# A change to a kernel

A Trainium2 kernel in raw Bass. Each change is traced through the code before it is run; then its result is given, and at the end why.

## The inputs

From the reference program:

~~~python
kernel_name = 'mk_prb_d1_jaxref_r8_58dbd1'
_drawn_inputs = setup_inputs
def setup_inputs(seed: int=0):
    np.random.seed(seed)
    _w = jnp.asarray
    def _L0_attn_setup():
        import jax, jax.numpy as jnp
        import numpy as np
        import math
        H = 16
        EPS = 1e-05
        key = jax.random.key(seed)
        ks = jax.random.split(key, 4)
        B, T, D = (2, 256, 128)
        s = 1.0 / math.sqrt(D)
        return {'x': jax.random.normal(ks[0], (B, T, D), dtype=jnp.float32), 'ln_g': jnp.ones((D,), jnp.float32), 'ln_b': jnp.zeros((D,), jnp.float32), 'Wq': jax.random.normal(ks[1], (D, D), jnp.float32) * s, 'bq': jnp.zeros((D,), jnp.float32), 'Wk': jax.random.normal(ks[2], (D, D), jnp.float32) * s, 'bk': jnp.zeros((D,), jnp.float32), 'Wv': jax.random.normal(ks[3], (D, D), jnp.float32) * s, 'bv': jnp.zeros((D,), jnp.float32)}
    _L0_attn_in = _L0_attn_setup()
    def _L0_ffn_setup():
        import jax, jax.numpy as jnp
        import numpy as np
        B, S, DIM = (2, 256, 128)
        HID = 256
        E, NSH, TOPK = (8, 2, 2)
        def _ffn(x, w1, w2, w3):
            return jax.nn.silu(x @ w1.T) * (x @ w3.T) @ w2.T
        key = jax.random.key(seed)
        ks = jax.random.split(key, 8)
        sc = 0.02
        return {'x': jax.random.normal(ks[0], (B, S, DIM), jnp.float32), 'router_w': jax.random.normal(ks[1], (E, DIM), jnp.float32) * sc, 'expert_bias': jnp.zeros((E,), jnp.float32), 'w1': jax.random.normal(ks[2], (E, HID, DIM), jnp.float32) * sc, 'w3': jax.random.normal(ks[3], (E, HID, DIM), jnp.float32) * sc, 'w2': jax.random.normal(ks[4], (E, DIM, HID), jnp.float32) * sc, 'sw1': jax.random.normal(ks[5], (NSH, HID, DIM), jnp.float32) * sc, 'sw3': jax.random.normal(ks[6], (NSH, HID, DIM), jnp.float32) * sc, 'sw2': jax.random.normal(ks[7], (NSH, DIM, HID), jnp.float32) * sc}
    _L0_ffn_in = _L0_ffn_setup()
    _d = {'L0_attn_x': _L0_attn_in['x'], 'L0_attn_ln_g': _L0_attn_in['ln_g'], 'L0_attn_ln_b': _L0_attn_in['ln_b'], 'L0_attn_Wq': _L0_attn_in['Wq'], 'L0_attn_bq': _L0_attn_in['bq'], 'L0_attn_Wk': _L0_attn_in['Wk'], 'L0_attn_bk': _L0_attn_in['bk'], 'L0_attn_Wv': _L0_attn_in['Wv'], 'L0_attn_bv': _L0_attn_in['bv'], 'L0_ffn_router_w': _L0_ffn_in['router_w'], 'L0_ffn_expert_bias': _L0_ffn_in['expert_bias'], 'L0_ffn_w1': _L0_ffn_in['w1'], 'L0_ffn_w3': _L0_ffn_in['w3'], 'L0_ffn_w2': _L0_ffn_in['w2'], 'L0_ffn_sw1': _L0_ffn_in['sw1'], 'L0_ffn_sw3': _L0_ffn_in['sw3'], 'L0_ffn_sw2': _L0_ffn_in['sw2']}
    _x0 = _d['L0_attn_x']
    _d['L0_attn_x'] = jax.random.normal(jax.random.fold_in(jax.random.key(seed), 1), (16, 512, 128), dtype=_x0.dtype)
    del _x0
    return _d
def setup_inputs(seed=0):
    import zlib
    import numpy as np
    out = dict(_drawn_inputs(seed))
    spreads = {'L0_attn_ln_g': (1.0, 0.6),
     'L0_attn_ln_b': (0.0, 0.391),
     'L0_attn_bq': (0.0, 2.0),
     'L0_attn_bk': (0.0, 2.0),
     'L0_attn_bv': (0.0, 0.401),
     'L0_ffn_expert_bias': (0.0, 0.8)}
    factors = {'L0_ffn_router_w': 8.0,
     'L0_ffn_w1': 8.0,
     'L0_ffn_w3': 8.0,
     'L0_ffn_w2': 8.0,
     'L0_ffn_sw1': 4.926,
     'L0_ffn_sw3': 4.899,
     'L0_ffn_sw2': 4.91}
    for name, (base, spread) in spreads.items():
        noise = np.random.default_rng([zlib.crc32(name.encode()), seed]).standard_normal(out[name].shape)
        drawn = base * np.exp(spread * noise) if base else spread * noise
        out[name] = jnp.asarray(drawn.astype(out[name].dtype))
    for name, factor in factors.items():
        out[name] = (out[name] * factor).astype(out[name].dtype)
    return out
~~~

## The kernel

This version passes the check below. Parts that the changes do not touch are left out, as marked.

~~~python
from contextlib import ExitStack
import concourse.bass as bass
from concourse import mybir
F32 = mybir.dt.float32
F32R = mybir.dt.float32r
U32 = mybir.dt.uint32
ALU = mybir.AluOpType
ACT = mybir.ActivationFunctionType
AX_X = mybir.AxisListType.X
P = 128
EPS = 1e-5
TERMS = 4
GROUP = 4
HI_SLOTS_Q = (0, 1)
LO_SLOT_Q = 2
HI_SLOTS_K = (0, 2)
LO_SLOT_K = 1
SHIFT_SLOT = 3
PROBS_RING = 4
TOP_K = 2
BANKS = 3
FAR_BELOW = -3.0e38
def prenorm_attention_moe(nc, x, vecs, wqkv, experts, router, router_bias, rank, tile_no, tri, ident_in, out):
    B, T, D = x.shape
    E = router.shape[1]
    NE = experts.shape[1]
    HID = experts.shape[2] // 3
    NB = T // P
    TB = B * NB
    HC = HID // P
    HEADS = 16
    DH = D // HEADS
    GROUPS = HEADS // GROUP
    SCALE = float(DH) ** -0.5
# ... lines 35 to 46 stand in the diff
            return outer.enter_context(nc.sbuf_tensor(name, shape, dt))
        ident = keep("ident", [P, P], F32)
        xn = keep("xn", [P, TB, D], F32)
        r2 = keep("r2", [P, TB], F32)
# ... lines 51 to 56 stand in the diff
        routed_block(nc, env)
        attention_block(nc, env)
def attention_block(nc, env):
    vecs, wqkv, out = (env[k] for k in ("vecs", "wqkv", "out"))
    B, T, D, NB, NE, HID, DH, HEADS, GROUPS, ROWS, G_ALL, SCALE = (
        env[k] for k in ("B", "T", "D", "NB", "NE", "HID", "DH", "HEADS", "GROUPS", "ROWS", "G_ALL", "SCALE"))
    routed_dram, base_dram, ident, xn_all, r2_all, picks, slots = (
        env[k] for k in ("routed_dram", "base_dram", "ident", "xn", "r2", "picks", "slots"))
    LAST_PREP = B - 2
    with ExitStack() as ctx:
        def sb(name, shape, dt):
            return ctx.enter_context(nc.sbuf_tensor(name, shape, dt))
        def sem(name):
            return ctx.enter_context(nc.semaphore(name))
# ... lines 71 to 75 left out
        xn = sb("xn_tile", [P, 2, NB, D], F32)
        xa = sb("xa", [P, NB, D], F32)
        r2 = sb("r2_tile", [P, NB], F32)
        slot = sb("slot_tile", [P, TOP_K, NB], U32)
        pick = sb("pick_tile", [P, TOP_K, NB], F32)
        routed = sb("routed", [P, TOP_K, NB, D], F32)
        base = sb("base", [P, 2, NB, D], F32)
        total = sb("total", [P, 2, NB, D], F32)
# ... lines 84 to 103 left out
        ps_out = ctx.enter_context(nc.psum_tensor("ps_out", [P, T], F32))
        ps_misc = ctx.enter_context(nc.psum_tensor("ps_misc", [P, T], F32))
# ... lines 106 to 133 left out
        TOTAL = TOP_K + 3
# ... lines 135 to 494 left out
        def _(dve):
# ... lines 496 to 510 left out
            def round_terms(kind, n, par):
                dve.wait_ge(misc_emptied, use_of(kind, n) + 1)
                src = {"q": qT, "k": kT}[kind]
                if kind == "q":
                    dst = q_terms[:, par, HI_SLOTS_Q[0]:HI_SLOTS_Q[1] + 1, :]
                else:
                    dst = k_terms[:, par, HI_SLOTS_K[0]:HI_SLOTS_K[1] + 1:2, :]
# ... lines 518 to 527 left out
            def finish_output(use, G, g, par, b_before=None):
# ... lines 529 to 536 left out
                dst = attn[:, par, :, g * GROUP * DH:(g + 1) * GROUP * DH].rearrange("p n (j d) -> p n j d", d=DH)
# ... lines 538 to 571 left out
            batches(dve, body)
            finish_output(misc_before(B - 1, GROUPS - 1) + 1, G_ALL - 1, GROUPS - 1, (B - 1) % 2)
def route_block(nc, env):
# ... lines 575 to 582 stand in the diff
    ROW = P // CHUNK
    with ExitStack() as ctx:
        def sb(name, shape, dt=F32):
            return ctx.enter_context(nc.sbuf_tensor(name, shape, dt))
        def sem(name):
# ... lines 588 to 615 stand in the diff
        cleared = sem("r_cleared")
        bn_done = sem("bn_done")
        moments_ready = sem("moments_ready")
# ... lines 619 to 621 left out
        xnT_ready = sem("xnT_ready")
        logitsT_done = sem("logitsT_done")
        logitsT_read = sem("logitsT_read")
# ... lines 625 to 638 stand in the diff
                sp.dma_start(xn[:, n * NB:(n + 1) * NB, :],
                             x[n].rearrange("(n p) d -> p n d", p=P)).then_inc(x_loaded[n], 16)
                if n == 1:
                    sp.dma_start(ident[:, :], ident_in).then_inc(params, 16)
                    sp.dma_start(w_router[:, :], router).then_inc(params, 16)
                    sp.dma_start(bias8[:, :], router_bias.partition_broadcast(P)).then_inc(params, 16)
                    sp.dma_start(rank8[:, :], rank.partition_broadcast(P)).then_inc(params, 16)
# ... lines 646 to 655 stand in the diff
            pool.memset(minus_half[:, :], -0.5).then_inc(consts, 1)
            pool.memset(zeros[:, :, :], 0.0).then_inc(consts, 1)
            pool.wait_ge(consts, 1)
            for c in range(CHUNKS):
# ... lines 660 to 663 left out
                pool.tensor_tensor(r2[:, t], coef[:, 5, t], minus_half[:, :], ALU.pow).then_inc(coef_step, 1)
        @block.tensor
        def _(pe):
            def logits(c):
# ... lines 668 to 682 left out
            for n in range(B):
                for part in normed:
                    pe.wait_ge(part, (n + 1) * NB // 2)
                if n >= 2:
                    pe.wait_ge(xnT_ready, n - 1)
                for t in range(NB):
                    mm = pe.transpose(ps_turn[:, n % 2, t * P:(t + 1) * P], xn[:, n * NB + t, :], ident[:, :])
                mm.then_inc(turned, 1)
# ... lines 691 to 702 stand in the diff
                act.wait_ge(coef_step, n // CHUNK * COEF + 3)
                for t in range(n * NB + NB // 2, (n + 1) * NB):
                    act.activation(xn[:, t, :], xn[:, t, :], ACT.Identity, bias=coef[:, 2, t:t + 1],
                                   scale=coef[:, 1, t:t + 1]).then_inc(normed[1], 1)
            def read_turned(n):
                act.wait_ge(turned, n + 1)
                if n >= 2 * CHUNK:
                    act.wait_ge(logitsT_done, n // CHUNK - 1)
                act.activation(xnT[:, n // CHUNK % 2, n % CHUNK, :], ps_turn[:, n % 2, :],
                               ACT.Copy).then_inc(xnT_ready, 1)
            for n in range(B + 1):
                if n < B:
# ... lines 715 to 725 stand in the diff
            def statistics(n):
                dve.wait_ge(x_loaded[n], 16)
                if n >= 2:
                    dve.wait_ge(moments_ready, (n - 1) * NB)
                for t in range(NB):
                    dve.bn_stats(bn[:, n % 2, t, :], xn[:, n * NB + t, :]).then_inc(bn_done, 1)
# ... lines 732 to 742 left out
            def coefficients(c):
                mean, var, ve, r, bias, vr, vrr, ve2 = parts(c)
                done = c * COEF
# ... lines 746 to 764 left out
            def read_logits(c):
                dve.wait_ge(logits_done, c + 1)
                src = ps_logits[:, :].rearrange("p (t j r) -> p j t r", t=NB, j=CHUNK)[:, :, :, 0:E]
                dst = logits_all[:, c * CB:(c + 1) * CB, :].rearrange("p (j t) e -> p j t e", j=CHUNK)
                bias = bias8[:, :].rearrange("p (o u e) -> p o u e", o=1, u=1).broadcast_to([P, CHUNK, NB, E])
                dve.tensor_tensor(dst, src, bias, ALU.add).then_inc(logits_read, 1)
            for c in range(CHUNKS + 2):
                for j in range(CHUNK):
# ... lines 773 to 776 left out
                    if 1 <= c <= CHUNKS:
# ... lines 778 to 780 left out
                        if j:
                            normalise(n - CHUNK)
                    if c >= 2 and j == 2:
                        read_logitsT(c - 2)
                    if c >= 2 and j == 3:
# ... lines 786 to 880 stand in the diff
    U = per_round * HC
    R = RING // U
    LAG = 4
    SPLIT = 2
    D_LAG = LAG // U
    W_RING = 4 if by_tile else 1
    assert LAG % U == 0 and RING % U == 0 and SPLIT <= U and (not by_tile or R == W_RING)
    with ExitStack() as ctx:
        def sb(label, shape, dt):
            return ctx.enter_context(nc.sbuf_tensor(f"{name}_{label}", shape, dt))
        def sem(label):
            return ctx.enter_context(nc.semaphore(f"{name}_{label}"))
        def ps(label, shape):
            return ctx.enter_context(nc.psum_tensor(f"{name}_{label}", shape, F32))
        w_raw = sb("w_raw", [P, 2, per_round, 3 * HID], F32)
        w = sb("w", [P, W_RING, 2, per_round, 3 * HID], F32R)
        xt = sb("xt", [P, 2, NB, D], F32)
# ... lines 898 to 901 left out
        p_hi = sb("p_hi", [P, RING, T], F32R)
        p_lo = sb("p_lo", [P, RING, T], F32R)
        res = sb("res", [P, 2, NB, D], F32)
        yT = sb("yT", [P, T], F32)
# ... lines 906 to 912 stand in the diff
        w_hi_ready = sem("w_hi_ready")
        w_lo_ready = sem("w_lo_ready")
        xt_loaded = [sem("xt_loaded0"), sem("xt_loaded1")]
# ... lines 916 to 926 left out
        yT_ready = sem("yT_ready")
        y_turned = sem("y_turned")
        y_ready = sem("y_ready")
        y_stored = [sem("y_stored0"), sem("y_stored1")]
        scattered = sem("scattered")
# ... lines 932 to 940 stand in the diff
                body(n, n % R)
        def exists(n):
            return not isinstance(n, int) or 0 <= n < rounds
        def later(n, k):
            return not isinstance(n, int) or n >= k
        def times(n, q, ring):
            return n // ring + 1 if isinstance(n, int) else (n - q % ring) // ring + 1
# ... lines 948 to 956 stand in the diff
                sp.dma_start(res[:, q % 2], residual(n)).then_inc(res_loaded[q % 2], 16)
            def load_weights(n, q):
                if later(n, 2):
                    sp.wait_ge(w_lo_ready, n - 1)
                e = sp.value_load(tile_expert[0:1, bass.ds(n, 1)], min_val=0, max_val=E - 1)
                sp.dma_start(w_raw[:, q % 2, 0], experts[:, bass.ds(e, 1), :].rearrange("p o c -> p (o c)")
                             ).then_inc(w_loaded[q % 2], 16)
            if not by_tile:
                sp.dma_start(w_raw[:, 0], experts[:, E:NE, :]).then_inc(w_loaded[0], 16)
# ... lines 966 to 973 stand in the diff
                    load_weights(n + 2, (q + 2) % R)
# ... lines 975 to 980 stand in the diff
        def _(pool):
            def split_weights(n, q):
                pool.wait_ge(w_hi_ready, n + 1)
                pool.tensor_tensor(w[:, q % W_RING, 1], w_raw[:, q % 2], w[:, q % W_RING, 0].bitcast(F32),
                                   ALU.subtract).then_inc(w_lo_ready, 1)
            if by_tile:
                def body(n, q):
                    if exists(n + 1):
                        split_weights(n + 1, (q + 1) % R)
# ... lines 990 to 996 stand in the diff
                pe.wait_ge(xt_loaded[q % 2], times(n, q, 2) * 16)
                if later(n, 1):
# ... lines 999 to 1002 left out
            def turn_out(n):
                pe.wait_ge(yT_ready, n + 1)
# ... lines 1005 to 1009 left out
            def up(n, q, u):
# ... lines 1011 to 1018 left out
                for third, bank, ready in ((0, ps_h1[:, u % 2, :], h1_ready), (1, ps_h3[:, u % 2, :], h3_ready)):
# ... lines 1020 to 1023 left out
                    pe.matmul(bank, w_hi, x_hi[:, q % 2, :], start=True, stop=False)
                    pe.matmul(bank, w_hi, x_lo[:, q % 2, :], start=False, stop=False)
                    pe.matmul(bank, w_lo, x_hi[:, q % 2, :], start=False, stop=True).then_inc(ready, 1)
# ... lines 1027 to 1037 stand in the diff
            def body(n, q):
                for u in range(U):
                    if exists(n):
                        up(n, q, u)
                    if u == 0 and exists(n + 1):
                        turn_in(n + 1, (q + 1) % R)
                    if u == U - 1 and exists(n - 1 - D_LAG):
# ... lines 1045 to 1050 stand in the diff
            def round_x(n, q):
                act.wait_ge(x_turned, n + 1)
                if later(n, 2):
                    act.wait_ge(h3_ready, (n - 1) * U)
                act.activation(x_hi[:, q % 2, :], ps_in[:, :], ACT.Copy).then_inc(x_hi_ready, 1)
            def round_weights(n, q):
                act.wait_ge(w_loaded[q % 2], times(n, q, 2) * 16)
                if later(n, W_RING):
                    act.wait_ge(down_done, (n - (W_RING - 1)) * U)
                act.activation(w[:, q % W_RING, 0], w_raw[:, q % 2], ACT.Copy).then_inc(w_hi_ready, 1)
            def silu(n, q, u):
                N = n * U + u
                act.wait_ge(h1_ready, N + 1)
                if not (isinstance(N, int) and N < RING):
                    act.wait_ge(prod_ready, N - (RING - 1))
                act.activation(gate[:, (q * U + u) % RING, :], ps_h1[:, u % 2, :], ACT.Silu).then_inc(gate_ready, 1)
            def round_product(N, r):
                act.wait_ge(prod_ready, N + 1)
                if not (isinstance(N, int) and N < RING):
                    act.wait_ge(down_done, N - (RING - 1))
                act.activation(p_hi[:, r, :], prod[:, r, :], ACT.Copy).then_inc(p_hi_ready, 1)
            def read_y(n, q):
# ... lines 1073 to 1088 stand in the diff
                        round_product(N, (q * U + u - SPLIT) % RING)
# ... lines 1090 to 1095 stand in the diff
                dve.wait_ge(x_hi_ready, n + 1)
                dve.tensor_tensor(x_lo[:, q % 2, :], ps_in[:, :], x_hi[:, q % 2, :].bitcast(F32),
                                  ALU.subtract).then_inc(x_lo_ready, 1)
# ... lines 1099 to 1112 left out
            def finish(n, q):
# ... lines 1114 to 1116 left out
                src = ps_out[:, :].rearrange("p (n d) -> p n d", d=D)
# ... lines 1118 to 1120 left out
                else:
                    dve.tensor_copy(y_out[:, q % 2], src).then_inc(y_ready, 1)
            def body(n, q):
                for u in range(U):
                    if exists(n):
                        multiply(n, q, u)
                    if u == 0 and exists(n + 1):
                        split_x(n + 1, (q + 1) % R)
                    N = n * U + (u - SPLIT)
                    if not isinstance(n, int) or 0 <= N < rounds * U:
# ... lines 1131 to 1137 stand in the diff
    from concourse.bass_utils import run_bass_kernel_spmd as run
    a = {k.replace("L0_attn_", "a_").replace("L0_ffn_", "f_"): np.asarray(v) for k, v in inputs.items()}
    x = np.ascontiguousarray(a["a_x"])
    D = x.shape[2]
# ... lines 1142 to 1170 left out
~~~

## The check

Each version is built for the chip and then run in the instruction-level simulator with its race detector on. The run must end, and the outputs must be finite and agree with the reference within bounds. A version can fail by a data race, a semaphore race, a deadlock, NaN or inf, wrong values, a read of memory that it has not written, or a refusal by the build. The simulator fills memory that was never written with NaN and refuses most reads of bytes that still belong to an earlier tile.

## Change 1, to the kernel above

~~~diff
--- before.py
+++ after.py
@@ -35,12 +35,15 @@
     ROWS = DH * TERMS
     G_ALL = B * GROUPS
     TILES = (TOP_K * B * T + E * (T - 1)) // T
+    SPARE = TILES - TOP_K * B
+    REGION = B * T + T
+    SLOTS = E * REGION + SPARE * T
     assert D == P and ROWS * GROUP == P and T == 512 and B % 2 == 0 and GROUPS == 4 and NB == 4
     assert tile_no.shape[0] >= TILES >= B
     def scratch(name, shape):
         return nc.dram_tensor(name, shape, F32, kind="Internal").ap()
-    slots_dram = scratch("slots_dram", [TILES * T, D])
-    routed_dram = scratch("routed_dram", [TILES * T, D])
+    slots_dram = scratch("slots_dram", [SLOTS, D])
+    routed_dram = scratch("routed_dram", [SLOTS, D])
     base_dram = scratch("base_dram", [B, P, NB, D])
     with ExitStack() as outer:
         def keep(name, shape, dt):
@@ -51,6 +54,13 @@
         picks = [keep(f"pick{k}", [P, TB], F32) for k in range(TOP_K)]
         slots = [keep(f"slot{k}", [P, TB], U32) for k in range(TOP_K)]
         tile_expert = keep("tile_expert", [P, TILES], U32)
+        tile_slot = keep("tile_slot", [P, TILES], U32)
+        logits = keep("logits", [P, TB, E], F32)
+        rank8 = keep("rank8", [P, E], F32)
+        numbers = keep("numbers", [P, TILES], F32)
+        before = keep("before", [P, P], F32)
+        ones = keep("ones", [P, P], F32)
+        zeros = keep("zeros", [P, NB, D], F32)
         env = locals()
         route_block(nc, env)
         shared_block(nc, env)
@@ -575,8 +585,9 @@
     x, router, router_bias, rank, tile_no, tri, ident_in = (
         env[k] for k in ("x", "router", "router_bias", "rank", "tile_no", "tri", "ident_in"))
     B, T, D, NB, TB, E, TILES = (env[k] for k in ("B", "T", "D", "NB", "TB", "E", "TILES"))
-    slots_dram, ident, xn, r2, picks, slots, tile_expert = (
-        env[k] for k in ("slots_dram", "ident", "xn", "r2", "picks", "slots", "tile_expert"))
+    slots_dram, ident, xn, r2, logits_all, rank8, numbers, before, ones, zeros, SPARE, SLOTS = (
+        env[k] for k in ("slots_dram", "ident", "xn", "r2", "logits", "rank8", "numbers", "before", "ones", "zeros",
+                         "SPARE", "SLOTS"))
     CHUNK = 4
     CHUNKS = B // CHUNK
     CB = CHUNK * NB
@@ -588,28 +599,15 @@
             return ctx.enter_context(nc.semaphore(name))
         w_router = sb("w_router", [P, E])
         bias8 = sb("bias8", [P, E])
-        rank8 = sb("rank8", [P, E])
-        numbers = sb("numbers", [P, TILES])
-        before = sb("before", [P, P])
-        ones = sb("ones", [P, P])
-        zeros = sb("zeros", [P, NB, D])
         minus_half = sb("minus_half", [P, CB])
         bn = sb("bn", [P, 2, NB, 6])
         moments = sb("moments", [P, TB, 2])
         coef = sb("coef", [P, 6, TB])
         xnT = sb("xnT", [P, 2, CHUNK, T])
         logitsT = sb("logitsT", [P, T])
-        wide_tiles = [sb(f"wide{n}", [P, TB, E]) for n in range(16)]
-        token_tiles = [sb(f"token{n}", [P, TB]) for n in range(9)]
-        expert_tiles = [sb(f"per_expert{n}", [P, E]) for n in range(5)]
-        more_than = sb("more_than", [P, E, B])
-        past = sb("past", [P, TILES, E])
-        expert_no = sb("expert_no", [P, TILES])
         ps_turn = ctx.enter_context(nc.psum_tensor("ps_turn", [P, 2, T], F32))
         ps_logitsT = ctx.enter_context(nc.psum_tensor("ps_logitsT", [P, T], F32))
         ps_logits = ctx.enter_context(nc.psum_tensor("ps_logits", [P, T], F32))
-        ps_within = ctx.enter_context(nc.psum_tensor("ps_within", [P, TB, E], F32))
-        ps_counts = ctx.enter_context(nc.psum_tensor("ps_counts", [P, TB, E], F32))
         params = sem("r_params")
         x_loaded = [sem(f"r_x_loaded{n}") for n in range(B)]
         consts = sem("r_consts")
@@ -625,14 +623,9 @@
         logits_done = sem("logits_done")
         logits_read = sem("logits_read")
         zeroed = sem("zeroed")
-        step = sem("r_step")
-        exp_ready = sem("r_exp_ready")
-        counted = sem("counted")
         block = ctx.enter_context(nc.Block())
         PARAMS = 6
         COEF = 7
-        STEP_DIFF = 11
-        STEP_PICKED = 13
         @block.sync
         def _(sp):
             for n in range(B):
@@ -646,10 +639,11 @@
                     sp.dma_start(numbers[:, :], tile_no[0:TILES].partition_broadcast(P)).then_inc(params, 16)
                     sp.dma_start(before[:, :], tri).then_inc(params, 16)
             sp.wait_ge(consts, 2)
-            for i in range(TILES):
-                sp.dma_start(slots_dram[i * T:(i + 1) * T].rearrange("(p n) d -> p n d", p=P),
+            for i in range(SPARE):
+                first = SLOTS - (SPARE - i) * T
+                sp.dma_start(slots_dram[first:first + T].rearrange("(p n) d -> p n d", p=P),
                              zeros[:, :, :]).then_inc(zeroed, 16)
-            sp.wait_ge(zeroed, 16 * TILES)
+            sp.wait_ge(zeroed, 16 * SPARE)
         @block.gpsimd
         def _(pool):
             pool.memset(ones[:, :], 1.0)
@@ -691,12 +685,6 @@
                 if n and n % CHUNK == 0:
                     logits(n // CHUNK - 1)
             logits(CHUNKS - 1)
-            pe.wait_ge(consts, 1)
-            pe.wait_ge(step, STEP_PICKED)
-            flat = wide_tiles[10][:, :, :].rearrange("p t e -> p (t e)")
-            pe.matmul(ps_within[:, :, :].rearrange("p t e -> p (t e)"), before[:, :], flat, start=True, stop=True)
-            pe.matmul(ps_counts[:, :, :].rearrange("p t e -> p (t e)"), ones[:, :], flat,
-                      start=True, stop=True).then_inc(counted, 1)
         @block.scalar
         def _(act):
             def normalise(n):
@@ -715,11 +703,8 @@
                     normalise(n)
                 if n:
                     read_turned(n - 1)
-            act.wait_ge(step, STEP_DIFF)
-            act.activation(token_tiles[5][:, :], token_tiles[4][:, :], ACT.Exp).then_inc(exp_ready, 1)
         @block.vector
         def _(dve):
-            logits_all = wide_tiles[0]
             dve.memset(ps_logitsT[:, :], 0.0).then_inc(cleared, 1)
             dve.wait_ge(cleared, 1)
             dve.wait_ge(params, 16 * PARAMS)
@@ -786,95 +771,215 @@
                         read_logits(c - 2)
                 if c < CHUNKS:
                     variance(c)
-            def by_token(v):
-                return v.rearrange("p (t o) -> p t o", o=1).broadcast_to([P, v.shape[1], E])
-            def by_expert(v, n=TB):
-                return v.rearrange("p (o e) -> p o e", o=1).broadcast_to([P, n, E])
-            (logits, eq1, key1, sel1, rest, eq2, key2, sel2, slot1, slot2, both, upto, earlier, place,
-             place_all, _) = (v[:, :, :] for v in wide_tiles)
-            m1, k1, m2, k2, diff, e, total, s1, s2 = (v[:, :] for v in token_tiles)
-            count, tiles, tiles_upto, tiles_before, first = (v[:, :] for v in expert_tiles)
-            w1, w2 = (v[:, :] for v in picks)
-            dve.wait_ge(consts, 1)
-            dve.wait_ge(logits_read, CHUNKS)
-            scan = dve.tensor_tensor_scan
-            one = ones[:, 0:TB]
-            steps = [
-                lambda: dve.tensor_reduce(m1, logits, AX_X, ALU.max),
-                lambda: dve.tensor_tensor(eq1, logits, by_token(m1), ALU.is_equal),
-                lambda: dve.tensor_tensor(key1, eq1, by_expert(rank8[:, :]), ALU.mult),
-                lambda: dve.tensor_reduce(k1, key1, AX_X, ALU.max),
-                lambda: dve.tensor_tensor(sel1, key1, by_token(k1), ALU.is_equal),
-                lambda: dve.scalar_tensor_tensor(out=rest, in0=sel1, scalar=FAR_BELOW, in1=logits,
-                                                 op0=ALU.mult, op1=ALU.add),
-                lambda: dve.tensor_reduce(m2, rest, AX_X, ALU.max),
-                lambda: dve.tensor_tensor(eq2, rest, by_token(m2), ALU.is_equal),
-                lambda: dve.tensor_tensor(key2, eq2, by_expert(rank8[:, :]), ALU.mult),
-                lambda: dve.tensor_reduce(k2, key2, AX_X, ALU.max),
-                lambda: dve.tensor_tensor(diff, m2, m1, ALU.subtract),
-                lambda: dve.tensor_tensor(sel2, key2, by_token(k2), ALU.is_equal),
-                lambda: dve.tensor_tensor(both, sel1, sel2, ALU.add),
-                lambda: dve.tensor_scalar(total, e, 1.0, None, ALU.add),
-                lambda: dve.reciprocal(w1, total),
-                lambda: dve.tensor_tensor(w2, e, w1, ALU.mult),
-            ]
-            steps += [lambda e_=e_: scan(upto[:, :, e_], one, ps_counts[:, :, e_], 0.0, ALU.mult, ALU.add)
-                      for e_ in range(E)]
-            steps += [
-                lambda: dve.tensor_scalar(count, upto[:, TB - 1, :], 1.0 / T, None, ALU.mult),
-                lambda: dve.tensor_tensor(more_than[:, :, :],
-                                          count.rearrange("p (e o) -> p e o", o=1).broadcast_to([P, E, B]),
-                                          numbers[:, 0:B].rearrange("p (o n) -> p o n", o=1).broadcast_to([P, E, B]),
-                                          ALU.is_gt),
-                lambda: dve.tensor_reduce(tiles, more_than[:, :, :], AX_X, ALU.add),
-                lambda: scan(tiles_upto, ones[:, 0:E], tiles, 0.0, ALU.mult, ALU.add),
-                lambda: dve.tensor_tensor(tiles_before, tiles_upto, tiles, ALU.subtract),
-                lambda: dve.tensor_scalar(first, tiles_before, float(T), None, ALU.mult),
-                lambda: dve.tensor_tensor(earlier, upto, ps_counts[:, :, :], ALU.subtract),
-                lambda: dve.tensor_tensor(place, earlier, ps_within[:, :, :], ALU.add),
-                lambda: dve.tensor_tensor(place_all, place, by_expert(first), ALU.add),
-                lambda: dve.tensor_tensor(slot1, place_all, sel1, ALU.mult),
-                lambda: dve.tensor_tensor(slot2, place_all, sel2, ALU.mult),
-                lambda: dve.tensor_reduce(s1, slot1, AX_X, ALU.add),
-                lambda: dve.tensor_reduce(s2, slot2, AX_X, ALU.add),
-                lambda: dve.tensor_copy(slots[0][:, :], s1),
-                lambda: dve.tensor_copy(slots[1][:, :], s2),
-                lambda: dve.tensor_tensor(past[:, :, :], by_expert(tiles_upto, TILES),
-                                          by_token(numbers[:, :]), ALU.is_le),
-                lambda: dve.tensor_reduce(expert_no[:, :], past[:, :, :], AX_X, ALU.add),
-                lambda: dve.tensor_scalar(tile_expert[:, :], expert_no[:, :], float(E - 1), None, ALU.min),
-            ]
-            for n, do in enumerate(steps):
-                if n == STEP_PICKED:
-                    dve.wait_ge(exp_ready, 1)
-                if n == STEP_PICKED + 3:
-                    dve.wait_ge(counted, 1)
-                do().then_inc(step, 1)
-                dve.wait_ge(step, n + 1)
 def shared_block(nc, env):
-    B, E = env["B"], env["E"]
-    x, xn, base_dram, slots_dram, slots, TB = (env[k] for k in ("x", "xn", "base_dram", "slots_dram", "slots", "TB"))
-    def scatter(pool, scattered):
-        for t in range(TB):
-            for k in range(TOP_K):
-                pool.indirect_dma_start(slots_dram, bass.IndirectOffsetOnAxis(ap=slots[k][:, t:t + 1], axis=0),
-                                        xn[:, t, :], None).then_inc(scattered, 16)
-        pool.wait_ge(scattered, 16 * TOP_K * TB)
-    NB = env["NB"]
-    def tokens(n):
-        return xn[:, bass.ds(n * NB, NB), :]
-    def residual(n):
-        src = x[n] if isinstance(n, int) else x[bass.ds(n, 1)].rearrange("o t d -> (o t) d")
-        return src.rearrange("(n p) d -> p n d", p=P)
-    def result(n):
-        return base_dram[n] if isinstance(n, int) else base_dram[bass.ds(n, 1)].rearrange("o p n d -> (o p) n d")
-    feed_forward(nc, env, "s", B, 2, tokens, result, residual=residual, meanwhile=scatter)
+    B, T, D, NB, TB, E, TILES, REGION = (env[k] for k in ("B", "T", "D", "NB", "TB", "E", "TILES", "REGION"))
+    (x, xn, base_dram, slots_dram, slots, picks, tile_expert, tile_slot, logits, rank8, numbers, before, ones,
+     zeros) = (env[k] for k in ("x", "xn", "base_dram", "slots_dram", "slots", "picks", "tile_expert", "tile_slot",
+                                "logits", "rank8", "numbers", "before", "ones", "zeros"))
+    CHUNK = 4
+    CHUNKS = B // CHUNK
+    CB = CHUNK * NB
+    PARTS = 8
+    STEPS = 20 + E
+    BOTH, COUNTED = 12, 13 + E
+    UNITS = 2 * env["HC"]
+    PICK_ROUNDS = CHUNKS * PARTS // UNITS
+    TABLE = CHUNKS * STEPS
+    with ExitStack() as ctx:
+        def sb(name, shape, dt=F32):
+            return ctx.enter_context(nc.sbuf_tensor(name, shape, dt))
+        def sem(name):
+            return ctx.enter_context(nc.semaphore(name))
+        eq1, key1, sel1, rest, eq2, key2, sel2, both, upto, earlier, place, slot1, slot2 = (
+            sb(name, [P, TB, E]) for name in ("eq1", "key1", "sel1", "rest", "eq2", "key2", "sel2", "both", "upto",
+                                              "earlier", "place", "in_slot1", "in_slot2"))
+        m1, k1, m2, k2, diff, e_diff, total, slot_no1, slot_no2 = (sb(name, [P, TB]) for name in (
+            "m1", "k1", "m2", "k2", "diff", "e_diff", "total_weight", "slot_no1", "slot_no2"))
+        region, count, tiles, tiles_upto, slots_over = (sb(name, [P, E]) for name in (
+            "region", "count", "tiles", "tiles_upto", "slots_over"))
+        first_free = sb("first_free", [P, E], U32)
+        more_than = sb("more_than", [P, E, B])
+        past = sb("past", [P, TILES, E])
+        past_slots = sb("past_slots", [P, TILES, E])
+        expert_no = sb("expert_no", [P, TILES])
+        shift_of = sb("shift_of", [P, TILES])
+        ps_place = ctx.enter_context(nc.psum_tensor("ps_place", [P, T], F32))
+        step = sem("pick_step")
+        region_ready = sem("region_ready")
+        placed = sem("placed")
+        exp_ready = sem("pick_exp_ready")
+        weight_step = sem("weight_step")
+        tails_cleared = sem("tails_cleared")
+        totals = ps_place[:, CB * E:CB * E + E]
+        def chunk_of(v, c):
+            return v[:, c * CB:(c + 1) * CB]
+        def by_token(v):
+            return v.rearrange("p (t o) -> p t o", o=1).broadcast_to([P, v.shape[1], E])
+        def by_expert(v, n):
+            return v.rearrange("p (o e) -> p o e", o=1).broadcast_to([P, n, E])
+        def begin_vector(dve):
+            dve.tensor_scalar(region[:, :], rank8[:, :], float(-REGION), float(E * REGION),
+                              ALU.mult, ALU.add).then_inc(region_ready, 1)
+        def pick(dve, c, part):
+            at = c * STEPS
+            lg, q1, y1, s1, rs, q2, y2, s2, bo, up, ea, pl, o1, o2 = (chunk_of(v, c) for v in (
+                logits, eq1, key1, sel1, rest, eq2, key2, sel2, both, upto, earlier, place, slot1, slot2))
+            a1, b1, a2, b2, df = (chunk_of(v, c) for v in (m1, k1, m2, k2, diff))
+            rank = by_expert(rank8[:, :], CB)
+            if part == 0:
+                if c:
+                    dve.wait_ge(step, at)
+                dve.tensor_reduce(a1, lg, AX_X, ALU.max).then_inc(step, 1)
+                dve.wait_ge(step, at + 1)
+                dve.tensor_tensor(q1, lg, by_token(a1), ALU.is_equal).then_inc(step, 1)
+                dve.wait_ge(step, at + 2)
+                dve.tensor_tensor(y1, q1, rank, ALU.mult).then_inc(step, 1)
+            elif part == 1:
+                dve.wait_ge(step, at + 3)
+                dve.tensor_reduce(b1, y1, AX_X, ALU.max).then_inc(step, 1)
+                dve.wait_ge(step, at + 4)
+                dve.tensor_tensor(s1, y1, by_token(b1), ALU.is_equal).then_inc(step, 1)
+                dve.wait_ge(step, at + 5)
+                dve.scalar_tensor_tensor(out=rs, in0=s1, scalar=FAR_BELOW, in1=lg,
+                                         op0=ALU.mult, op1=ALU.add).then_inc(step, 1)
+            elif part == 2:
+                dve.wait_ge(step, at + 6)
+                dve.tensor_reduce(a2, rs, AX_X, ALU.max).then_inc(step, 1)
+                dve.wait_ge(step, at + 7)
+                dve.tensor_tensor(q2, rs, by_token(a2), ALU.is_equal).then_inc(step, 1)
+                dve.wait_ge(step, at + 8)
+                dve.tensor_tensor(y2, q2, rank, ALU.mult).then_inc(step, 1)
+            elif part == 3:
+                dve.wait_ge(step, at + 9)
+                dve.tensor_reduce(b2, y2, AX_X, ALU.max).then_inc(step, 1)
+                dve.wait_ge(step, at + 10)
+                dve.tensor_tensor(s2, y2, by_token(b2), ALU.is_equal).then_inc(step, 1)
+                dve.wait_ge(step, at + 11)
+                dve.tensor_tensor(bo, s1, s2, ALU.add).then_inc(step, 1)
+            elif part == 4:
+                dve.wait_ge(step, at + BOTH)
+                for e in range(E):
+                    start = upto[:, c * CB - 1, e:e + 1] if c else 0.0
+                    dve.tensor_tensor_scan(up[:, :, e], ones[:, 0:CB], bo[:, :, e], start,
+                                           ALU.mult, ALU.add).then_inc(step, 1)
+                dve.wait_ge(step, at + (BOTH + E))
+                dve.tensor_tensor(ea, up, bo, ALU.subtract).then_inc(step, 1)
+            elif part == 6:
+                dve.wait_ge(placed, c + 1)
+                dve.wait_ge(region_ready, 1)
+                dve.tensor_tensor(pl, ps_place[:, 0:CB * E].rearrange("p (t e) -> p t e", e=E),
+                                  by_expert(region[:, :], CB), ALU.add).then_inc(step, 1)
+                dve.wait_ge(step, at + (COUNTED + 1))
+                dve.tensor_tensor(o1, pl, s1, ALU.mult).then_inc(step, 1)
+                dve.tensor_tensor(o2, pl, s2, ALU.mult).then_inc(step, 1)
+            elif part == 7:
+                dve.wait_ge(step, at + (COUNTED + 3))
+                dve.tensor_reduce(chunk_of(slot_no1, c), o1, AX_X, ALU.add).then_inc(step, 1)
+                dve.tensor_reduce(chunk_of(slot_no2, c), o2, AX_X, ALU.add).then_inc(step, 1)
+                dve.wait_ge(step, at + (COUNTED + 5))
+                dve.tensor_copy(chunk_of(slots[0], c), chunk_of(slot_no1, c)).then_inc(step, 1)
+                dve.tensor_copy(chunk_of(slots[1], c), chunk_of(slot_no2, c)).then_inc(step, 1)
+        def table(dve, part):
+            at = TABLE
+            if part == 0:
+                dve.wait_ge(placed, CHUNKS + 1)
+                dve.tensor_scalar(count[:, :], totals, 1.0 / T, None, ALU.mult).then_inc(step, 1)
+                dve.tensor_tensor(first_free[:, :], totals, region[:, :], ALU.add).then_inc(step, 1)
+                dve.wait_ge(step, at + 2)
+                dve.tensor_tensor(more_than[:, :, :],
+                                  count[:, :].rearrange("p (e o) -> p e o", o=1).broadcast_to([P, E, B]),
+                                  numbers[:, 0:B].rearrange("p (o n) -> p o n", o=1).broadcast_to([P, E, B]),
+                                  ALU.is_gt).then_inc(step, 1)
+                dve.wait_ge(step, at + 3)
+                dve.tensor_reduce(tiles[:, :], more_than[:, :, :], AX_X, ALU.add).then_inc(step, 1)
+            elif part == 1:
+                dve.wait_ge(step, at + 4)
+                dve.tensor_tensor_scan(tiles_upto[:, :], ones[:, 0:E], tiles[:, :], 0.0,
+                                       ALU.mult, ALU.add).then_inc(step, 1)
+                dve.tensor_scalar(slots_over[:, :], tiles[:, :], float(-T), float(REGION),
+                                  ALU.mult, ALU.add).then_inc(step, 1)
+                dve.wait_ge(step, at + 6)
+                dve.tensor_tensor(past[:, :, :], by_expert(tiles_upto[:, :], TILES), by_token(numbers[:, :]),
+                                  ALU.is_le).then_inc(step, 1)
+            elif part == 2:
+                dve.wait_ge(step, at + 7)
+                dve.tensor_reduce(expert_no[:, :], past[:, :, :], AX_X, ALU.add).then_inc(step, 1)
+                dve.tensor_tensor(past_slots[:, :, :], past[:, :, :], by_expert(slots_over[:, :], TILES),
+                                  ALU.mult).then_inc(step, 1)
+                dve.wait_ge(step, at + 9)
+                dve.tensor_reduce(shift_of[:, :], past_slots[:, :, :], AX_X, ALU.add).then_inc(step, 1)
+            elif part == 3:
+                dve.wait_ge(step, at + 10)
+                dve.tensor_scalar(tile_expert[:, :], expert_no[:, :], float(E - 1), None, ALU.min).then_inc(step, 1)
+                dve.scalar_tensor_tensor(out=tile_slot[:, :], in0=numbers[:, :], scalar=float(T), in1=shift_of[:, :],
+                                         op0=ALU.mult, op1=ALU.add).then_inc(step, 1)
+                dve.tensor_tensor(diff[:, :], m2[:, :], m1[:, :], ALU.subtract).then_inc(step, 1)
+        def while_vector(dve, n, u):
+            if isinstance(n, int) and 0 <= n < PICK_ROUNDS:
+                pick(dve, (n * UNITS + u) // PARTS, (n * UNITS + u) % PARTS)
+            if isinstance(n, int) and n == B - 2:
+                table(dve, u)
+        def while_tensor(pe, n, u):
+            if not isinstance(n, int):
+                return
+            if 0 <= n < PICK_ROUNDS and (n * UNITS + u) % PARTS == 5:
+                c = (n * UNITS + u) // PARTS
+                pe.wait_ge(step, c * STEPS + COUNTED)
+                flat = ps_place[:, 0:CB * E]
+                pe.matmul(flat, before[:, :], chunk_of(both, c).rearrange("p t e -> p (t e)"), start=True, stop=False)
+                pe.matmul(flat, ones[:, :], chunk_of(earlier, c).rearrange("p t e -> p (t e)"),
+                          start=False, stop=True).then_inc(placed, 1)
+            if n == B - 3 and u == UNITS - 1:
+                pe.wait_ge(step, TABLE)
+                pe.matmul(totals, ones[:, :], upto[:, TB - 1, :], start=True, stop=True).then_inc(placed, 1)
+        def scatter(pool, scattered):
+            for c in range(CHUNKS):
+                pool.wait_ge(step, (c + 1) * STEPS)
+                for t in range(c * CB, (c + 1) * CB):
+                    for k in range(TOP_K):
+                        pool.indirect_dma_start(slots_dram,
+                                                bass.IndirectOffsetOnAxis(ap=slots[k][:, t:t + 1], axis=0),
+                                                xn[:, t, :], None).then_inc(scattered, 16)
+            pool.wait_ge(scattered, 16 * TOP_K * TB)
+        def end_sync(sp):
+            sp.wait_ge(step, TABLE + 2)
+            for e in range(E):
+                row = sp.value_load(first_free[0:1, e:e + 1], min_val=0, max_val=E * REGION - T)
+                sp.dma_start(slots_dram[bass.ds(row, T)].rearrange("(p n) d -> p n d", p=P),
+                             zeros[:, :, :]).then_inc(tails_cleared, 16)
+            sp.wait_ge(tails_cleared, 16 * E)
+        def end_scalar(act):
+            act.wait_ge(step, TABLE + 13)
+            act.activation(e_diff[:, :], diff[:, :], ACT.Exp).then_inc(exp_ready, 1)
+        def end_vector(dve):
+            dve.wait_ge(exp_ready, 1)
+            dve.tensor_scalar(total[:, :], e_diff[:, :], 1.0, None, ALU.add).then_inc(weight_step, 1)
+            dve.wait_ge(weight_step, 1)
+            dve.reciprocal(picks[0][:, :], total[:, :]).then_inc(weight_step, 1)
+            dve.wait_ge(weight_step, 2)
+            dve.tensor_tensor(picks[1][:, :], e_diff[:, :], picks[0][:, :], ALU.mult).then_inc(weight_step, 1)
+        def tokens(sp, n):
+            return xn[:, bass.ds(n * NB, NB), :]
+        def residual(n):
+            src = x[n] if isinstance(n, int) else x[bass.ds(n, 1)].rearrange("o t d -> (o t) d")
+            return src.rearrange("(n p) d -> p n d", p=P)
+        def result(sp, n):
+            return base_dram[n] if isinstance(n, int) else base_dram[bass.ds(n, 1)].rearrange("o p n d -> (o p) n d")
+        feed_forward(nc, env, "s", B, 2, tokens, result, residual=residual, lead=PICK_ROUNDS,
+                     meanwhile={"vector": while_vector, "tensor": while_tensor, "gpsimd": scatter,
+                                "begin_vector": begin_vector, "end_sync": end_sync, "end_scalar": end_scalar,
+                                "end_vector": end_vector})
 def routed_block(nc, env):
-    slots_dram, routed_dram, T = (env[k] for k in ("slots_dram", "routed_dram", "T"))
+    slots_dram, routed_dram, T, tile_slot, SLOTS = (
+        env[k] for k in ("slots_dram", "routed_dram", "T", "tile_slot", "SLOTS"))
     def rows(dram):
-        return lambda n: dram[bass.ds(n * T, T)].rearrange("(n p) d -> p n d", p=P)
+        def at(sp, n):
+            first = sp.value_load(tile_slot[0:1, bass.ds(n, 1)], min_val=0, max_val=SLOTS - T)
+            return dram[bass.ds(first, T)].rearrange("(n p) d -> p n d", p=P)
+        return at
     feed_forward(nc, env, "t", env["TILES"], 1, rows(slots_dram), rows(routed_dram), by_tile=True)
-def feed_forward(nc, env, name, rounds, per_round, tokens, result, residual=None, meanwhile=None, by_tile=False):
+def feed_forward(nc, env, name, rounds, per_round, tokens, result, residual=None, meanwhile=None, by_tile=False,
+                 lead=None):
     T, D, NB, E, NE, HID, HC = (env[k] for k in ("T", "D", "NB", "E", "NE", "HID", "HC"))
     experts, ident, tile_expert = (env[k] for k in ("experts", "ident", "tile_expert"))
     RING = 8
@@ -906,7 +1011,8 @@
         y_out = sb("y_out", [P, 2, NB, D], F32)
         ps_h1 = ps("ps_h1", [P, 2, T])
         ps_h3 = ps("ps_h3", [P, 2, T])
-        ps_y = ps("ps_y", [P, 2, T])
+        Y_BANKS = 1 if meanwhile else 2
+        ps_y = ps("ps_y", [P, Y_BANKS, T])
         ps_in = ps("ps_in", [P, T])
         ps_out = ps("ps_out", [P, T])
         w_loaded = [sem("w_loaded0"), sem("w_loaded1")]
@@ -932,9 +1038,10 @@
         block = ctx.enter_context(nc.Block())
         def each_round(eng, body, first=-1):
             last = rounds - R - rounds % R
-            for n in range(first, 2 * R):
+            peeled = lead or 2 * R
+            for n in range(first, peeled):
                 body(n, n % R)
-            with eng.Fori(2, last // R) as turn:
+            with eng.Fori(peeled // R, last // R) as turn:
                 for q in range(R):
                     body(turn * R + q, q)
             for n in range(last, rounds + D_LAG + 2):
@@ -948,9 +1055,10 @@
         @block.sync
         def _(sp):
             def load_tokens(n, q):
+                src = tokens(sp, n)
                 if later(n, 2):
                     sp.wait_ge(x_turned, n - 1)
-                sp.dma_start(xt[:, q % 2], tokens(n)).then_inc(xt_loaded[q % 2], 16)
+                sp.dma_start(xt[:, q % 2], src).then_inc(xt_loaded[q % 2], 16)
             def load_residual(n, q):
                 if later(n, 2):
                     sp.wait_ge(y_ready, n - 1)
@@ -966,8 +1074,9 @@
             def body(n, q):
                 done = n - 2 - D_LAG
                 if exists(done):
+                    dst = result(sp, done)
                     sp.wait_ge(y_ready, done + 1)
-                    sp.dma_start(result(done), y_out[:, (q - D_LAG) % 2]).then_inc(y_stored[(q - D_LAG) % 2], 16)
+                    sp.dma_start(dst, y_out[:, (q - D_LAG) % 2]).then_inc(y_stored[(q - D_LAG) % 2], 16)
                 if exists(n + 2):
                     load_tokens(n + 2, (q + 2) % R)
                 if by_tile and exists(n + 2):
@@ -975,6 +1084,8 @@
                 if residual and exists(n - D_LAG):
                     load_residual(n - D_LAG, (q - D_LAG) % R)
             each_round(sp, body, -2)
+            if meanwhile:
+                meanwhile["end_sync"](sp)
             for k, stored in enumerate(y_stored):
                 sp.wait_ge(stored, 16 * ((rounds + 1 - k) // 2))
         @block.gpsimd
@@ -990,7 +1101,7 @@
                 each_round(pool, body)
             else:
                 split_weights(0, 0)
-                meanwhile(pool, scattered)
+                meanwhile["gpsimd"](pool, scattered)
         @block.tensor
         def _(pe):
             def turn_in(n, q):
@@ -1027,11 +1138,11 @@
             def down(n, q, u):
                 e, hc = u // HC, u % HC
                 pe.wait_ge(p_lo_ready, n * U + (u + 1))
-                if u == 0 and later(n, 2):
-                    pe.wait_ge(yT_ready, n - 1)
+                if u == 0 and later(n, Y_BANKS):
+                    pe.wait_ge(yT_ready, n + 1 - Y_BANKS)
                 cols = slice(2 * HID + hc * P, 2 * HID + (hc + 1) * P)
                 w_hi, w_lo = (w[:, q % W_RING, k, e, cols] for k in range(2))
-                bank, r = ps_y[:, q % 2, :], (q * U + u) % RING
+                bank, r = ps_y[:, q % Y_BANKS, :], (q * U + u) % RING
                 pe.matmul(bank, w_hi, p_hi[:, r, :], start=(u == 0), stop=False)
                 pe.matmul(bank, w_hi, p_lo[:, r, :], start=False, stop=False)
                 pe.matmul(bank, w_lo, p_hi[:, r, :], start=False, stop=(u == U - 1)).then_inc(down_done, 1)
@@ -1045,6 +1156,8 @@
                         turn_out(n - 1 - D_LAG)
                     if exists(n - D_LAG):
                         down(n - D_LAG, (q - D_LAG) % R, u)
+                    if meanwhile:
+                        meanwhile["tensor"](pe, n, u)
             each_round(pe, body)
         @block.scalar
         def _(act):
@@ -1073,16 +1186,18 @@
                 act.wait_ge(down_done, n * U + U)
                 if later(n, 1):
                     act.wait_ge(y_turned, n)
-                act.activation(yT[:, :], ps_y[:, q % 2, :], ACT.Copy).then_inc(yT_ready, 1)
+                act.activation(yT[:, :], ps_y[:, q % Y_BANKS, :], ACT.Copy).then_inc(yT_ready, 1)
             def body(n, q):
                 for u in range(U):
+                    if u == 0 and Y_BANKS == 1 and exists(n - 1 - D_LAG):
+                        read_y(n - 1 - D_LAG, (q - 1 - D_LAG) % R)
                     if exists(n):
                         silu(n, q, u)
                     if u == 0 and by_tile and exists(n + 1):
                         round_weights(n + 1, (q + 1) % R)
                     if u == 0 and exists(n + 1):
                         round_x(n + 1, (q + 1) % R)
-                    if u == 0 and exists(n - 1 - D_LAG):
+                    if u == 0 and Y_BANKS == 2 and exists(n - 1 - D_LAG):
                         read_y(n - 1 - D_LAG, (q - 1 - D_LAG) % R)
                     N = n * U + (u - SPLIT)
                     if not isinstance(n, int) or 0 <= N < rounds * U:
@@ -1090,6 +1205,8 @@
             if not by_tile:
                 round_weights(0, 0)
             each_round(act, body)
+            if meanwhile:
+                meanwhile["end_scalar"](act)
         @block.vector
         def _(dve):
             def split_x(n, q):
@@ -1131,7 +1248,13 @@
                         split_product(N, (q * U + u - SPLIT) % RING)
                     if u == U - 1 and exists(n - 1 - D_LAG):
                         finish(n - 1 - D_LAG, (q - 1 - D_LAG) % R)
+                    if meanwhile:
+                        meanwhile["vector"](dve, n, u)
+            if meanwhile:
+                meanwhile["begin_vector"](dve)
             each_round(dve, body)
+            if meanwhile:
+                meanwhile["end_vector"](dve)
 def kernel(**inputs):
     import numpy as np
     import concourse.bacc as bacc
~~~

### Trace

1. The diff, hunk by hunk.
 - Top level: DRAM scratch becomes `[SLOTS, D]`; new `tile_slot`, and `logits`, `rank8`, `numbers`, `before`, `ones`, `zeros` become outer buffers.
 - `route_block`: loses the selection steps, two PSUM tensors, `step`, `exp_ready`, `counted`; the zeroing covers `SPARE` tiles.
 - `shared_block`: gains `pick`, `table`, `while_tensor`, the `end_*` hooks, `ps_place`, and semaphores `step`, `placed`, `region_ready`, `exp_ready`, `weight_step`, `tails_cleared`.
 - `routed_block`: row address from `tile_slot` by `value_load`.
 - `feed_forward`: `lead` sets the peeled rounds; `Y_BANKS`; `read_y` moves; hooks are called per unit and at the ends.

2. Constants. `x` is (16, 512, 128), so B=16, NB=4, TB=64; E=8, HID=256, HC=2. TILES = (2·8192 + 8·511)//512 = 20472//512 = 39. SPARE = 39−32 = 7, REGION = 8192+512 = 8704, SLOTS = 69632+3584 = 73216. All slot numbers are below 2^24, so exact in fp32. In the shared block U = 2·2 = 4, R = 8//4 = 2, D_LAG = 1, UNITS = 4, CHUNKS = 4, CB = 16, PICK_ROUNDS = 32//4 = 8, STEPS = 28, COUNTED = 21, TABLE = 112.

3. Route block removals. The removed waits `consts`, `logits_read` and the step chain guarded readers that now sit in the next block. `ones`, `before`, `rank8`, `numbers` and `zeros` are still written in route's block under those names, the last by the pool's memset and the others by DMA or memset; `logits_all` is now bound to env `logits` and still written by `read_logits`. The pool's `ones` memset comes in the same block as before. How a Block closes is not printed beyond its use; the passing code also handed `xn` and `slots` across it. No fault is evident in the printed lines.

4. PSUM and SBUF space. Shared block: h1 2, h3 2, y 1, in 1, out 1, `ps_place` 1, total 8 banks of 2 KiB, which fits exactly. `totals` starts at column CB·E = 128 and spans 8 columns, inside the bank. Wide tiles are 13·2 KiB = 26 KiB, beside four-ring buffers of 16 KiB each and `xn` at 32 KiB; unseen buffers prevent an exact total, but the visible sum stays well under 208 KiB.

5. Does `step` add up? Parts 0 to 3 give 3 each: 12 = BOTH. Part 4 gives 8 scans plus one subtract: 21 = COUNTED. Part 6 gives 3: 24, and the wait `at + (COUNTED + 1)` is 22, after `pl`. Part 7 gives 4: 28 = STEPS, with waits at 24 and 26. Table: 114, 115, 116; 118, 119; 121, 122; 125. `TABLE + 13` is 125. Every count agrees.

6. Chunk pairing of DVE and PE. For c=0 part 4 is unit 4, n=1,u=0; PE runs `% PARTS == 5` at n=1,u=1, waiting `step` 21; DVE part 6 at n=1,u=2 waits `placed` 1. For c=3 part 4 is unit 28, n=7,u=0; PE at n=7,u=1 waits 105; DVE part 6 waits `placed` 4. All lie in n=0..7. Overwriting `flat` for chunk c+1 waits 28(c+1)+21, past the earlier read. After the four chunks `placed` stands at 4 and `step` at 112.

7. Are n=0..7 Python ints? `peeled = lead or 2 * R` is 8 and `range(first, peeled)` covers −1..7, so `isinstance(n, int)` holds. The picks are issued.

8. The rest of the rounds: `last = rounds - R - rounds % R` = 16−2−0 = 14. `eng.Fori(peeled // R, last // R)` is Fori(4, 7): turns 4, 5, 6, with `body(turn * R + q, q)`, that is n = 8..13 as runtime expressions. The tail is `range(last, rounds + D_LAG + 2)` = 14..18, ints again.

9. On which trip does `table` run? `n == B - 2` is 14, an int in the tail; u=0..3 gives its four parts. Part 0 opens with `dve.wait_ge(placed, CHUNKS + 1)`, that is 5.

10. Who raises `placed` from 4 to 5? Only `if n == B - 3 and u == UNITS - 1:` in `while_tensor`, the matmul into `totals`. B−3 = 13. Round 13 is turn 6, q=1 of the Fori loop, so n is not an int there, and `while_tensor` begins `if not isinstance(n, int): return`. The int values handed to it are −1..7 and 14..18; 13 is not among them. Could an inclusive upper bound help? It would only add further runtime rounds, never an int 13. The `totals` matmul is therefore never emitted, and `placed` ends at 4.

11. Consequence. DVE at n=14,u=0 has already issued `multiply(14, 0)` and `split_x(15, …)`, then blocks on `placed >= 5`. The printed increments of `placed` are those four and the missing one, so nothing releases it. PE goes on until it needs `x_lo` or product results of later units, ACT waits on `prod_ready`, and SP in `end_sync` waits `TABLE + 2` = 114 with `step` at 112. The hang does not depend on schedule.

12. `Y_BANKS = 1` ordering: PE `down(n-1)` at round n waits `yT_ready` ≥ n−1, provided by ACT's `read_y(n-2)` now at the head of round n, before `silu(n, 0)`. That read needs `down_done` through round n−2, whose last product is rounded by ACT in round n−1 at u=1 and multiplied by PE in round n−1. No cycle comes from this, and the bank's next start=True write is behind the read.

13. Scatter: the wait `(c + 1) * STEPS` covers the slot copies of chunk c, and `xn` is final. Rows cleared by `end_sync` begin at each region's first free row, beyond scattered rows; those clears come after the wait that never ends. No race is met earlier.

14. New operands: `pl` and `count` read one PSUM tensor each on the Vector engine, consistent with the Trainium skill's PSUM page, which allows at most one PSUM tensor input per VectorE instruction. `first_free` is likewise one PSUM and one SBUF input. The matmul over `both` and `earlier` is F32, 128 columns, one bank. Nothing is refused on these lines.

15. Weighing: slot arithmetic, counts, banks and the pick pipeline hold. The one fault is certain: the round-13 matmul falls inside the runtime loop and is skipped, while round 14 waits for it. The forecast is that the Vector engine waits for ever on `placed` at 5, a deadlock, met before any output could be wrong.

Verdict before the run: it deadlocks (chance of passing: 3 in 100).

### Result

The version deadlocked.

~~~text
DeadlockException: Deadlock detected!
simulate(): machine quiescent with 15 timeline(s) still parked — deadlock:
  The program has branches, so an instruction said to be still to come may never run.
  Core 0: DVE is stuck at I-3157 (TensorScalarPtr, kernel.py:886): placed (Sem133) is 4 and must be >= 5. Everything found on this core that adds to it has run; PE I-1789 (Matmult, kernel.py:930) is the last in program order.
  Core 0: SP is stuck at I-819 (DMACopy, kernel.py:1079): s_y_ready (Sem157) is 12 and must be >= 13. DVE I-3197 (TensorTensor, kernel.py:1237) would add 1, but comes 23 instructions after I-3157, where DVE is stuck; 3 more instructions would add to it.
  Core 0: PL is stuck at I-3
~~~

## Trying a fix

Step 10 found this: DVE's `placed` at 4, needing 5, is the skipped `totals` matmul of round 13. SP's `s_y_ready` at 12 follows from DVE's stop; the PL line is cut. Round `PICK_ROUNDS - 1` is a Python int and finishes the picks, so the matmul belongs there.

~~~diff
--- before.py
+++ after.py
@@ -930,5 +930,5 @@
                 pe.matmul(flat, ones[:, :], chunk_of(earlier, c).rearrange("p t e -> p (t e)"),
                           start=False, stop=True).then_inc(placed, 1)
-            if n == B - 3 and u == UNITS - 1:
+            if n == PICK_ROUNDS - 1 and u == UNITS - 1:
                 pe.wait_ge(step, TABLE)
                 pe.matmul(totals, ones[:, :], upto[:, TB - 1, :], start=True, stop=True).then_inc(placed, 1)
~~~

At round 7, unit 3, PE issues that unit's feed-forward work before waiting for `step` at 112, which DVE's part 7 supplies without needing the new matmul. The wait also covers the last read of `ps_place`; later rounds leave that bank alone, so round 14 finds `placed` at 5. No space is added. The table, tail clears beside scatters, and runtime row addresses run for the first time and may hide a second fault, but their printed arithmetic agrees. Chance of passing: 85 in 100.

The patched version passed the check.

The run confirms the cause: with the `totals` matmul in integer round 7 the check passes, the later table, tail clears and runtime row addresses included; the patched version was not run on a chip. The patch supplies the missing producer, so it cures the fault. With it PE waits for `step` 112 in the unit in which DVE issues part 7. No other printed hook names a runtime round.

## Why change 1 failed

The deciding rule comes from the code: a hook that returns on a runtime `n` emits nothing there, whatever round numbers the runtime loop passes through. Before the change, `route_block` emitted its count matmuls and their `counted` increment in straight-line code, so no loop split could drop them. The wait has no other increment, so a chip would hang too; the Trainium skill's page on debugging hangs names unsatisfiable semaphore waits as a cause.

The trace in hindsight. The trace's forecast was right, and steps 8 to 10 decided it.

Step 11 is false where it says "SP in `end_sync` waits `TABLE + 2` = 114". SP stops earlier, at the store in round n=15: `done` is 15 − 2 − 1 = 12, so `sp.wait_ge(y_ready, done + 1)` needs 13, which `finish(12)` would raise at n=14, u=3 on the stuck DVE.

The first run settles the pick pipeline of steps 5 and 6 as far as all four chunk matmuls. The space sum of step 4 rested on left-out buffers, and the build accepted it. The patched version's pass bears out the table counts of step 5 and the clears of step 13 in the simulator.

To carry over. When a hook acts only on integer rounds of a loop that is partly a runtime `Fori`, compute which rounds stay integers, and check that each round number it names, the producer's as well as the waiter's, is among them.
